# A change to a kernel

A Trainium2 kernel in raw Bass. Each change is traced through the code before it is run; then its result is given, and at the end why.

## The inputs

From the reference program:

~~~python
kernel_name = 'mk_recurrent_d1_jaxref_r4_39b83b'
_drawn_inputs = setup_inputs
def setup_inputs(seed: int=0):
    np.random.seed(seed)
    _w = jnp.asarray
    def _L0_attn_setup():
        import jax, jax.numpy as jnp
        import numpy as np
        import math
        DIM = 256
        HEADS = 16
        HEAD_DIM = DIM // HEADS
        B, N = (1, 1024)
        key = jax.random.key(seed)
        k1, k2, k3, k4 = jax.random.split(key, 4)
        content = jax.random.normal(k1, (B, N, DIM), dtype=jnp.float32)
        Wq = jnp.eye(DIM, dtype=jnp.float32) + 0.02 * jax.random.normal(k2, (DIM, DIM), dtype=jnp.float32)
        Wk = jnp.eye(DIM, dtype=jnp.float32) + 0.02 * jax.random.normal(k3, (DIM, DIM), dtype=jnp.float32)
        Wv = jnp.eye(DIM, dtype=jnp.float32) + 0.02 * jax.random.normal(k4, (DIM, DIM), dtype=jnp.float32)
        return {'content': content, 'Wq': Wq, 'Wk': Wk, 'Wv': Wv}
    _L0_attn_in = _L0_attn_setup()
    def _L0_ffn_setup():
        import jax, jax.numpy as jnp
        import numpy as np
        BLOCK = 16
        _GRID = jnp.array([0.0, 0.5, 1.0, 1.5, 2.0, 3.0, 4.0, 6.0], dtype=jnp.float32)
        _MID = jnp.array([0.25, 0.75, 1.25, 1.75, 2.5, 3.5, 5.0], dtype=jnp.float32)
        def fp4_quant_dequant(x):
            shape = x.shape
            xb = x.reshape(shape[:-1] + (shape[-1] // BLOCK, BLOCK))
            scale = jnp.max(jnp.abs(xb), axis=-1, keepdims=True) / 6.0
            scale = jnp.maximum(scale, jnp.float32(1e-12))
            xn = xb / scale
            idx = jnp.searchsorted(_MID, jnp.abs(xn))
            q = _GRID[idx] * jnp.sign(xn) * scale
            return q.reshape(shape)
        def fp4_linear(x, w):
            xq = fp4_quant_dequant(x)
            wq = fp4_quant_dequant(w)
            return jnp.einsum('bsk,nk->bsn', xq, wq)
        key = jax.random.key(seed)
        k1, k2, k3, k4 = jax.random.split(key, 4)
        H, I = (256, 704)
        x = jax.random.normal(k1, (4, 1024, H), dtype=jnp.float32)
        w_gate = jax.random.normal(k2, (I, H), dtype=jnp.float32) * 0.02
        w_up = jax.random.normal(k3, (I, H), dtype=jnp.float32) * 0.02
        w_down = jax.random.normal(k4, (H, I), dtype=jnp.float32) * 0.02
        return {'x': x, 'w_gate': w_gate, 'w_up': w_up, 'w_down': w_down}
    _L0_ffn_in = _L0_ffn_setup()
    _d = {'L0_attn_content': _L0_attn_in['content'], 'L0_attn_Wq': _L0_attn_in['Wq'], 'L0_attn_Wk': _L0_attn_in['Wk'], 'L0_attn_Wv': _L0_attn_in['Wv'], 'L0_ffn_w_gate': _L0_ffn_in['w_gate'], 'L0_ffn_w_up': _L0_ffn_in['w_up'], 'L0_ffn_w_down': _L0_ffn_in['w_down']}
    _x0 = _d['L0_attn_content']
    _d['L0_attn_content'] = jax.random.normal(jax.random.fold_in(jax.random.key(seed), 1), (4, 2048, 256), dtype=_x0.dtype)
    del _x0
    return _d
def setup_inputs(seed=0):
    import zlib
    import numpy as np
    out = dict(_drawn_inputs(seed))
    spreads = {}
    factors = {'L0_attn_Wq': 8.0,
     'L0_attn_Wk': 8.0,
     'L0_attn_Wv': 8.0,
     'L0_ffn_w_gate': 8.0,
     'L0_ffn_w_up': 8.0,
     'L0_ffn_w_down': 8.0}
    for name, (base, spread) in spreads.items():
        noise = np.random.default_rng([zlib.crc32(name.encode()), seed]).standard_normal(out[name].shape)
        drawn = base * np.exp(spread * noise) if base else spread * noise
        out[name] = jnp.asarray(drawn.astype(out[name].dtype))
    for name, factor in factors.items():
        out[name] = (out[name] * factor).astype(out[name].dtype)
    return out
~~~

## The kernel

This version passes the check below. Parts that the changes do not touch are left out, as marked.

~~~python
from contextlib import ExitStack
import concourse.bass as bass
from concourse import mybir
ALU = mybir.AluOpType
ACT = mybir.ActivationFunctionType
AX = mybir.AxisListType
F32 = mybir.dt.float32
BF16 = mybir.dt.bfloat16
I32 = mybir.dt.int32
P = 128
HEADS = 16
QB = 16
# ... lines 13 to 23 left out
        self.QT = self.N // P
        self.HD = self.D // HEADS
# ... lines 26 to 29 left out
        self.BH = self.B * HEADS
# ... lines 31 to 34 left out
def prepare(nc, s, t, dram):
    with ExitStack() as ctx:
        def sb(name, shape, dt):
            return ctx.enter_context(nc.sbuf_tensor(name, shape, dt))
        def sem(name):
            return ctx.enter_context(nc.semaphore(name))
# ... lines 41 to 51 left out
        turned = [ctx.enter_context(nc.psum_tensor(f"w_turned{i}", [P, 8 * P], F32)) for i in range(4)]
# ... lines 53 to 68 left out
        def _(sp):
# ... lines 70 to 81 left out
        def _(pool):
# ... lines 83 to 91 left out
        def _(dve):
# ... lines 93 to 109 left out
            for b in range(s.B):
                dve.wait_ge(x_loaded[b], 16)
                for i in range(b * s.QT, (b + 1) * s.QT):
                    last = dve.bn_stats(stats[:, i, :], t["xg"][:, i * D:(i + 1) * D])
# ... lines 114 to 138 left out
        def _(pe):
            pe.wait_ge(ident_step, 4)
            pe.wait_ge(w_quantised, 1)
            for n, (kind, a, c, src) in enumerate(turns()):
                if n >= 4:
                    pe.wait_ge(w_copied, n - 3)
                for r in range(FFC):
                    rows = P if r < FFC - 1 else FFR
                    if kind == "in":
                        last = pe.transpose(turned[n % 4][:, r * P:(r + 1) * P], src[:, r, c * P:(c + 1) * P], t["ident"][:])
                    else:
                        last = pe.transpose(turned[n % 4][0:rows, r * P:(r + 1) * P], src[:, a, r * P:r * P + rows], t["ident"][:])
                last.then_inc(w_turned, 1)
        @block.scalar
        def _(act):
# ... lines 154 to 164 left out
def project(nc, s, t, dram):
    with ExitStack() as ctx:
        def sb(name, shape, dt):
            return ctx.enter_context(nc.sbuf_tensor(name, shape, dt))
        def sem(name):
            return ctx.enter_context(nc.semaphore(name))
        D, DC, HD = s.D, s.DC, s.HD
        TG = 4
        W = TG * P
# ... lines 174 to 179 left out
        ps_x = ctx.enter_context(nc.psum_tensor("ps_x", [P, DC * W], F32))
        ps_qk = [ctx.enter_context(nc.psum_tensor(f"ps_qk{i}", [P, DC * W], F32)) for i in range(2)]
        ps_v = ctx.enter_context(nc.psum_tensor("ps_v", [P, TG * D], F32))
# ... lines 183 to 197 left out
        def _(dve):
# ... lines 199 to 204 left out
            with dve.Fori(0, STEPS // 2) as i:
                for p in range(2):
                    g = 2 * i + p
                    dve.wait_ge(xT_turned, g)
                    for k in range(TG):
                        tile = g * TG + k
                        last = dve.tensor_scalar(xn[:, p, k * D:(k + 1) * D], t["xg"][:, bass.ds(tile * D, D)],
# ... lines 212 to 224 left out
        def _(pe):
            pe.sem_inc(xT_turned, 1)
            pe.sem_inc(v_ready, 1)
            with pe.Fori(0, STEPS // 2) as i:
                for p in range(2):
# ... lines 230 to 232 left out
                    for c in range(DC):
                        for k in range(TG):
                            last = pe.transpose(ps_x[:, c * W + k * P:c * W + (k + 1) * P],
# ... lines 236 to 238 left out
                    for w in range(2):
                        pe.wait_ge(rest_ready, 2 * g + w)
                        for m in range(DC):
                            for c in range(DC):
                                last = pe.matmul(ps_qk[w][:, m * W:(m + 1) * W], t["w_qkv"][:, w, c, m * P:(m + 1) * P],
# ... lines 244 to 246 left out
                    for k in range(TG):
                        for c in range(DC):
                            last = pe.matmul(ps_v[:, k * D:(k + 1) * D], xnT[:, p, c, k * P:(k + 1) * P],
# ... lines 250 to 252 left out
        def _(act):
# ... lines 254 to 268 left out
        def _(pool):
# ... lines 270 to 278 left out
        def _(sp):
# ... lines 280 to 293 left out
def feed_forward(nc, s, t, dram):
    with ExitStack() as ctx:
        def sb(name, shape, dt):
            return ctx.enter_context(nc.sbuf_tensor(name, shape, dt))
        def sem(name):
            return ctx.enter_context(nc.semaphore(name))
        D, DC, FF, FFC, FFR, HALF = s.D, s.DC, s.FF, s.FFC, s.FFR, s.HALF
# ... lines 301 to 317 left out
        ps_x = ctx.enter_context(nc.psum_tensor("ps_fx", [P, 512], F32))
        ps_h = ctx.enter_context(nc.psum_tensor("ps_fh", [P, 8 * P], F32))
        ps_o = ctx.enter_context(nc.psum_tensor("ps_fo", [P, 512], F32))
# ... lines 321 to 340 left out
        def _(dve):
# ... lines 342 to 354 left out
            def steps_of_x(i, p):
# ... lines 356 to 358 left out
                dve.tensor_scalar(xmagic[:, p], xmagic[:, p], 1.0, HALF_STEP, ALU.max, ALU.mult).then_inc(x_magic, 1)
            def hidden(i, p):
# ... lines 361 to 363 left out
                dve.tensor_tensor(h[:, p].rearrange("p (a n) -> p a n", a=2), ps_up[:, :, 0:HALF],
                                  gated[:, p].rearrange("p (a n) -> p a n", a=2), ALU.mult).then_inc(h_chain, 1)
# ... lines 366 to 368 left out
                dve.tensor_scalar(hsc[:, p, 1], hsc[:, p, 0], 1.0 / 6.0, SCALE_FLOOR, ALU.mult, ALU.max).then_inc(h_chain, 1)
                dve.wait_ge(h_chain, H0 + HC * i + 3)
                dve.reciprocal(hsc[:, p, 2], hsc[:, p, 1]).then_inc(h_chain, 1)
                dve.wait_ge(h_chain, H0 + HC * i + 4)
                dve.tensor_scalar(hsc[:, p, 2], hsc[:, p, 2], TIES_DOWN, None, ALU.mult).then_inc(h_chain, 1)
            def steps_of_h(i, p):
# ... lines 375 to 377 left out
                dve.tensor_scalar(hmagic[:, p], hmagic[:, p], 1.0, HALF_STEP, ALU.max, ALU.mult).then_inc(h_magic, 1)
            def result(i, p):
                dve.wait_ge(out_silu, i + 1)
                dve.tensor_scalar(t["xg"][:, bass.ds(i * D, D)], g_out[:, p], 1.0, None, ALU.mult).then_inc(g_step, 1)
            def step(i, p, x=True, h=True, o=True):
                if x:
                    normalise(i + 1, 1 - p)
                if h:
                    hidden(i, p)
                if x:
                    steps_of_x(i + 1, 1 - p)
                if o:
                    result(i - 1, 1 - p)
                if h:
                    steps_of_h(i, p)
            dve.sem_inc(h_chain, H0)
            step(-1, 1, h=False, o=False)
            step(0, 0, o=False)
            with dve.Fori(0, T // 2 - 1) as j:
                for p in (1, 0):
                    step(2 * j + (1 if p else 2), p)
            step(T - 1, 1, x=False)
            step(T, 0, x=False, h=False)
        @block.gpsimd
        def _(pool):
            def scale_x(i, p):
                pool.wait_ge(x_chain, XC * i + XC)
                pool.tensor_tensor(split_blocks(xv[:, p]), split_blocks(xn[:, p]), per_block(xsc[:, p, 2]), ALU.mult).then_inc(x_scaled, 1)
            def round_x(i, p):
                pool.wait_ge(x_magic, 2 * i + 2)
                pool.tensor_tensor(xv[:, p], xv[:, p], xmagic[:, p], ALU.add).then_inc(xq_step, 1)
# ... lines 409 to 412 left out
                pool.tensor_tensor(split_blocks(xq[:, p]), split_blocks(xv[:, p]), per_block(xsc[:, p, 1]), ALU.mult).then_inc(xq_step, 1)
            def scale_h(i, p):
                pool.wait_ge(h_chain, H0 + HC * i + HC)
                pool.tensor_tensor(split_blocks(h[:, p]), split_blocks(h[:, p]), per_block(hsc[:, p, 2]), ALU.mult).then_inc(h_scaled, 1)
            def round_h(i, p):
                pool.wait_ge(h_magic, 2 * i + 2)
                pool.tensor_tensor(h[:, p], h[:, p], hmagic[:, p], ALU.add).then_inc(hq_step, 1)
# ... lines 420 to 423 left out
                pool.tensor_tensor(split_blocks(hq[:, p]), split_blocks(h[:, p]), per_block(hsc[:, p, 1]), ALU.mult).then_inc(hq_step, 1)
            def step(i, p, x=True, h=True, o=True):
                if x:
                    scale_x(i + 1, 1 - p)
                if x:
                    round_x(i + 1, 1 - p)
                if h:
                    scale_h(i, p)
                if h:
                    round_h(i, p)
# ... lines 434 to 436 left out
            step(-1, 1, h=False, o=False)
            step(0, 0, o=False)
            with pool.Fori(0, T // 2 - 1) as j:
                for p in (1, 0):
                    step(2 * j + (1 if p else 2), p)
            step(T - 1, 1, x=False)
            step(T, 0, x=False, h=False)
        @block.tensor
        def _(pe):
            def turn_x(i, p):
                pe.wait_ge(xq_step, 3 * i + 9)
                pe.wait_ge(xqT_ready, i)
                for c in range(DC):
                    last = pe.transpose(ps_x[:, c * P:(c + 1) * P], xq[:, p, c * P:(c + 1) * P], t["ident"][:])
                last.then_inc(xq_turned, 1)
            def gate_up(i, p):
                pe.wait_ge(xqT_ready, i + 1)
                pe.wait_ge(h_chain, HC * i)
                for w, ps in enumerate((ps_gate, ps_up)):
                    for a in range(2):
                        for c in range(DC):
                            last = pe.matmul(ps[:, a, 0:HALF], xqT[:, p, c * P:(c + 1) * P],
                                             t["w_in"][:, c, (2 * w + a) * HALF:(2 * w + a + 1) * HALF],
                                             start=(c == 0), stop=(c == DC - 1))
                    last.then_inc(up_done, 1)
            def turn_h(i, p):
                pe.wait_ge(hq_step, 3 * i + 9)
                pe.wait_ge(hqT_ready, 2 * i)
                for c in range(FFC):
                    rows = P if c < FFC - 1 else FFR
                    last = pe.transpose(ps_h[0:rows, c * P:(c + 1) * P], hq[:, p, c * P:c * P + rows], t["ident"][:])
                last.then_inc(hq_turned, 1)
            def down(i, p):
                pe.wait_ge(hqT_ready, 2 * i + 2)
                pe.wait_ge(out_silu, i)
                for c in range(FFC):
                    rows = P if c < FFC - 1 else FFR
                    last = pe.matmul(ps_o[:, 0:D], hqT[0:rows, p, c, :], t["w_out"][0:rows, c, :],
                                     start=(c == 0), stop=(c == FFC - 1))
                last.then_inc(out_done, 1)
            def step(i, p, x=True, h=True, o=True):
                if x:
                    turn_x(i + 1, 1 - p)
                if o:
                    turn_h(i - 1, 1 - p)
                if o:
                    down(i - 1, 1 - p)
                if x:
                    gate_up(i + 1, 1 - p)
            pe.sem_inc(xq_turned, 2)
            pe.sem_inc(hq_turned, 2)
            step(-1, 1, h=False, o=False)
            step(0, 0, o=False)
            with pe.Fori(0, T // 2 - 1) as j:
                for p in (1, 0):
                    step(2 * j + (1 if p else 2), p)
            step(T - 1, 1, x=False)
            step(T, 0, x=False, h=False)
        @block.scalar
        def _(act):
            def copy_x(i, p):
                act.wait_ge(xq_turned, i + 3)
                act.wait_ge(up_done, 2 * i)
                act.activation(xqT[:, p], ps_x[:, 0:D], ACT.Copy).then_inc(xqT_ready, 1)
            def gate(i, p):
                act.wait_ge(up_done, 2 * i + 1)
                act.wait_ge(h_chain, HC * i)
                act.activation(gated[:, p].rearrange("p (a n) -> p a n", a=2), ps_gate[:, :, 0:HALF], ACT.Silu).then_inc(gate_silu, 1)
            def copy_h(i, p):
                act.wait_ge(hq_turned, i + 3)
                act.wait_ge(out_done, i)
                act.activation(hqT[:, p, 0:FFC - 1, :], ps_h[:, 0:(FFC - 1) * P].rearrange("p (c n) -> p c n", n=P), ACT.Copy).then_inc(hqT_ready, 1)
                act.activation(hqT[0:FFR, p, FFC - 1, :], ps_h[0:FFR, (FFC - 1) * P:FFC * P], ACT.Copy).then_inc(hqT_ready, 1)
            def result(i, p):
                act.wait_ge(out_done, i + 1)
                act.wait_ge(g_step, i)
                act.activation(g_out[:, p], ps_o[:, 0:D], ACT.Silu).then_inc(out_silu, 1)
            def step(i, p, x=True, h=True, o=True):
                if o:
                    copy_h(i - 1, 1 - p)
                if x:
                    copy_x(i + 1, 1 - p)
                if o:
                    result(i - 1, 1 - p)
                if x:
                    gate(i + 1, 1 - p)
            step(-1, 1, h=False, o=False)
            step(0, 0, o=False)
            with act.Fori(0, T // 2 - 1) as j:
                for p in (1, 0):
                    step(2 * j + (1 if p else 2), p)
            step(T - 1, 1, x=False)
            step(T, 0, x=False, h=False)
def attention(nc, s, t, dram):
    with ExitStack() as ctx:
        def sb(name, shape, dt):
            return ctx.enter_context(nc.sbuf_tensor(name, shape, dt))
        def sem(name):
            return ctx.enter_context(nc.semaphore(name))
        N, QT, HD, BH, D = s.N, s.QT, s.HD, s.BH, s.D
        PR = 6 * HD
        BANK = 512
        BANKS = N // BANK
# ... lines 540 to 546 stand in the diff
        v = sb("v", [P, BUFS, QT, 32], F32)
        negmax = sb("negmax", [P, BUFS, BANKS, QT], F32)
        negall = sb("negall", [P, BUFS, QT], F32)
        nrest = sb("nrest", [P, QT], F32)
        nparts = sb("nparts", [P, P // QT, QT], BF16)
# ... lines 552 to 558 stand in the diff
        zeros = sb("zeros", [P, QT], F32)
        ones_17 = sb("ones_17", [P, 32], F32)
# ... lines 561 to 566 stand in the diff
        ps_o = ctx.enter_context(nc.psum_tensor("ps_o", [P, BANK], F32))
        order_of_tiles = [0, 1, 4, 15, 5, 14, 6, 13, 7, 12, 8, 11, 9, 10, 2, 3]
        units = []
        for q in order_of_tiles:
            free = (q + 1) * P // BANK
            b = 0
            while b < BANKS:
                n = 2 if b % 2 == 0 and b + 2 <= free else 1
                units.append((q, b, n))
                b += n
        U = len(units)
        def first_behind(u):
            q, b, n = units[u]
            return max((q + 1) * P, b * BANK)
        sums = [first_behind(u) < (units[u][1] + units[u][2]) * BANK for u in range(U)]
        NSUM = sum(sums)
        def owner(u):
            _, b, n = units[u]
            for back in range(u - 1, u - 1 - U, -1):
                _, b2, n2 = units[back % U]
                if b2 < b + n and b < b2 + n2:
                    return back % U, back < 0
# ... lines 589 to 618 stand in the diff
        scanned = sem("scanned")
        max_ready = sem("max_ready")
        sum_ready = sem("sum_ready")
        negall_ready = sem("negall_ready")
# ... lines 623 to 628 stand in the diff
        applied = sem("applied")
        o_copied = sem("o_copied")
        behind_step = sem("behind_step")
# ... lines 632 to 647 stand in the diff
            def load(i, n):
                b, h = i // HEADS, i % HEADS
                cols, toks = bass.ds(h * HD, HD), bass.ds(b * N, N)
                for r, (q_part, k_part) in enumerate(((0, 0), (0, 1), (0, 2), (1, 0), (1, 1), (2, 0))):
                    for dst, w, part in ((qT[n], 0, q_part), (kT[n], 1, k_part)):
                        sp.dma_start(dst[r * HD:(r + 1) * HD, :], dram["qk"][w, part, cols, toks]).then_inc(loaded[n], 16)
# ... lines 654 to 676 stand in the diff
            pool.memset(zeros[:], 0.0).then_inc(consts, 1)
            pool.memset(causal[:], 1.0).then_inc(consts, 1)
            pool.memset(ones_17[:], 0.0).then_inc(consts, 1)
            pool.memset(nparts[:], 0.0).then_inc(consts, 1)
            pool.wait_ge(consts, CONSTS - 1)
            pool.memset(ones_17[:, HD + 1:HD + 2], 1.0)
            pool.affine_select(out=causal[:, 0], in_=causal[:, 0], compare_op=ALU.is_ge, fill=0.0, base=0,
                               pattern=[[1, P]], channel_multiplier=-1)
            pool.affine_select(out=causal[:, 1], in_=causal[:, 1], compare_op=ALU.is_gt, fill=0.0, base=0,
                               pattern=[[-1, P]], channel_multiplier=1).then_inc(consts, 1)
            pool.wait_ge(consts, CONSTS)
            def split(i, n):
# ... lines 689 to 695 stand in the diff
                pool.wait_ge(split_step, at + 2)
# ... lines 697 to 782 stand in the diff
                        pe.wait_ge(max_ready, U * h + o + 1)
                for a in range(b, b + banks):
# ... lines 785 to 805 stand in the diff
                    slot = j // CG + (1 if g <= diagonal else 0)
# ... lines 807 to 848 stand in the diff
                act.wait_ge(max_ready, U * i + u + 1)
# ... lines 850 to 887 stand in the diff
            LAG = 1
            steps(act, step)
def finish(nc, s, t, dram):
    with ExitStack() as ctx:
        W = s.QT * s.D
        x = ctx.enter_context(nc.sbuf_tensor("x_again", [P, 2, W], F32))
        x_loaded = [ctx.enter_context(nc.semaphore(f"x_again_loaded{p}")) for p in range(2)]
        added = ctx.enter_context(nc.semaphore("added"))
        out_stored = ctx.enter_context(nc.semaphore("out_stored"))
        block = ctx.enter_context(nc.Block())
        @block.sync
        def _(sp):
            for b in range(s.B):
                if b >= 2:
                    sp.wait_ge(added, b - 1)
                sp.dma_start(x[:, b % 2].rearrange("p (i d) -> p i d", d=s.D),
                             dram["x"][b].rearrange("(i p) d -> p i d", p=P)).then_inc(x_loaded[b % 2], 16)
        @block.vector
        def _(dve):
            for b in range(s.B):
                dve.wait_ge(x_loaded[b % 2], 16 * (b // 2 + 1))
                part = t["xg"][:, b * W:(b + 1) * W]
                dve.tensor_tensor(part, part, x[:, b % 2], ALU.add).then_inc(added, 1)
        @block.scalar
        def _(act):
            for b in range(s.B):
# ... lines 914 to 917 left out
def causal_attention_times_fp4_ffn(nc, x, wq, wk, wv, w_gate, w_up, w_down, out):
    s = Shapes(x, w_gate)
    dram = {
        "x": x, "w_qkv": (wq, wk, wv), "w_gate": w_gate, "w_up": w_up, "w_down": w_down, "out": out,
        "qk": nc.dram_tensor("qk_parts", [2, 3, s.D, s.TOKENS], BF16, kind="Internal").ap(),
        "v": nc.dram_tensor("v_rows", [s.B, HEADS, P, s.QT * 32], F32, kind="Internal").ap(),
    }
    with ExitStack() as ctx:
        def sb(name, shape, dt):
            return ctx.enter_context(nc.sbuf_tensor(name, shape, dt))
        t = {
            "xg": sb("xg", [P, s.TILES * s.D + s.D], F32),
            "ident": sb("ident", [P, P], F32), "ident_bf": sb("ident_bf", [P, P], BF16),
# ... lines 931 to 942 left out
def kernel(**inputs):
# ... lines 944 to 949 left out
    for name in _INS:
        a = _np.ascontiguousarray(inputs[name])
        arrays[f"in_{name}_dram"] = a
        args.append(nc.dram_tensor(f"in_{name}_dram", a.shape, _mybir.dt.from_np(a.dtype), kind="ExternalInput").ap())
    shape = inputs["L0_attn_content"].shape
    args.append(nc.dram_tensor("out_0_dram", shape, _mybir.dt.float32, kind="ExternalOutput").ap())
# ... lines 956 to 958 left out
~~~

## The check

Each version is built for the chip and then run in the instruction-level simulator with its race detector on. The run must end, and the outputs must be finite and agree with the reference within bounds. A version can fail by a data race, a semaphore race, a deadlock, NaN or inf, wrong values, a read of memory that it has not written, or a refusal by the build. The simulator fills memory that was never written with NaN and refuses most reads of bytes that still belong to an earlier tile.

## Change 1, to the kernel above

~~~diff
--- before.py
+++ after.py
@@ -540,7 +540,7 @@
         CG = 4
         SLOTS = QT // CG
         BUFS = 3
-        PROW = 3
+        PROW = 4
         TB = 3
         qT = [sb(f"qT{n}", [PR + 3, N], BF16) for n in range(BUFS)]
         kT = [sb(f"kT{n}", [PR + 3, N], BF16) for n in range(BUFS)]
@@ -552,7 +552,7 @@
         nrows = sb("nrows", [3 * QT, P], BF16)
         behind = sb("behind", [P, BUFS, BANKS, QT], F32)
         lower = sb("lower", [P, BANKS, QT], F32)
-        bsum = sb("bsum", [P, BANKS, QT], F32)
+        bsum = sb("bsum", [P, 2, QT], F32)
         probs = sb("probs", [P, PROW, QT, P], F32)
         masked = sb("masked", [P, PROW, 2, P], F32)
         causal = sb("causal", [P, 2, P], F32)
@@ -561,6 +561,7 @@
         o_sb = sb("o_sb", [P, BANK], F32)
         r_sb = sb("r_sb", [P, SLOTS, CG, 18], F32)
         den = sb("den", [P, SLOTS, CG], F32)
+        den_behind = sb("den_behind", [P, BUFS, QT], F32)
         y = sb("y", [P, SLOTS, CG, HD], F32)
         ps_scan = ctx.enter_context(nc.psum_tensor("ps_scan", [P, BANKS * BANK], F32))
         ps_t = [ctx.enter_context(nc.psum_tensor(f"ps_t{n}", [P, BANK], F32)) for n in range(TB)]
@@ -589,30 +590,56 @@
         chunks = [(j, a, min(4, QT - a)) for j in range(QT) for a in range(j, QT, 4)]
         K = len(chunks)
         last_chunk = [max(k for k in range(K) if chunks[k][0] == j) for j in range(QT)]
-        TK = K + 2
-        assert TK % TB == 0
-        ROWS_AT, FROM, TO = 3, 9, U - 8
+        FROM, ROWS_AT = 10, 3
         order = []
-        k = 0
+        after = {}
+        for j in range(QT):
+            after.setdefault(last_chunk[j] + TB, []).append(("apply", j))
+        after.setdefault(K + 4, []).append(("copy", 0))
+        after.setdefault(K + 7, []).append(("turn", 0))
+        after.setdefault(K + 9, []).append(("result", 0))
+        after.setdefault(K + 12, []).append(("inverse", 0))
+        after.setdefault(K + 15, []).append(("gate", 0))
         for u in range(U):
-            order.append(("unit", u))
+            order.append(("unit", u, 0))
             if u == ROWS_AT:
-                order.append(("rows", 0))
-            while k < K and k < (u + 1 - FROM) * K / (TO - FROM):
-                for j in range(QT):
-                    if last_chunk[j] == k - TB:
-                        order.append(("apply", j))
-                order.append(("chunk", k))
-                k += 1
-            if u == TO + 1:
-                order += [("apply", j) for j in range(QT) if last_chunk[j] >= K - TB]
-            if u == TO + 2:
-                order.append(("copy", 0))
-            if u == TO + 4:
-                order.append(("turn", 0))
-            if u == TO + 6:
-                order.append(("result", 0))
-        assert k == K
+                order.append(("rows", 0, 1))
+            for k in range(-K, K):
+                if u <= FROM + k * U / K < u + 1:
+                    now, back = (k, 1) if k >= 0 else (k + K, 2)
+                    order += [(what, j, back) for what, j in after.get(now, [])]
+                    if back == 1:
+                        order += [(what, j, 2) for what, j in after.get(now + K, [])]
+                    order.append(("chunk", now, back))
+        assert sum(x[0] == "chunk" for x in order) == K and sum(x[0] == "apply" for x in order) == QT
+        assert [x[0] for x in order].count("result") == 1
+        full = [x for x in order if x[0] in ("rows", "chunk", "turn")]
+        FRONT = [x for x in full if x[2] == 1]
+        TAIL = [x for x in full if x[2] == 2]
+        TK = len(full)
+        assert TK % TB == 0 and full[-TB:] == FRONT[-TB:]
+        def turn(step, what, k, back):
+            known = isinstance(step, int)
+            seq = FRONT if known and step == 1 else TAIL if known and step == BH + 1 else full
+            at = seq.index((what, k, back))
+            own = sum(x[0] != "turn" for x in seq[:at])
+            if known and step == 1:
+                return at, own, at % TB
+            return (len(FRONT) + TK * (step - 2) + at, len(FRONT) + (TK - 1) * (step - 2) + own,
+                    (len(FRONT) + at) % TB)
+        def turn_before(step, what, k, back):
+            known = isinstance(step, int)
+            seq = FRONT if known and step == 1 else TAIL if known and step == BH + 1 else full
+            at = seq.index((what, k, back)) - TB
+            if at >= 0:
+                other, at_step = seq[at], step
+            elif known and step == 1:
+                return None
+            else:
+                other, at_step = full[at], step - 1
+                if known and step == 2:
+                    other = FRONT[at]
+            return other[0], turn(at_step, *other)[1]
         LOADS = 13
         loaded = [sem(f"loaded{n}") for n in range(BUFS)]
         consts = sem("consts")
@@ -623,6 +650,7 @@
         split_step = sem("split_step")
         turned = sem("turned")
         turn_read = sem("turn_read")
+        result_read = sem("result_read")
         rows_set = [sem(f"rows_set{n}") for n in range(BUFS)]
         lower_ready = sem("lower_ready")
         mask_ready = sem("mask_ready")
@@ -632,16 +660,25 @@
         y_step = sem("y_step")
         inverse_ready = sem("inverse_ready")
         NS, NB, NY = 5, 3, 5
-        A0 = QT + 1
         CONSTS = 7 + BUFS
         def start(eng, semaphore, value):
             eng.sem_inc(semaphore, value)
+        def wait(eng, semaphore, value):
+            if not isinstance(value, int) or value > 0:
+                eng.wait_ge(semaphore, value)
+        def exists(head):
+            return not isinstance(head, int) or 0 <= head < BH
+        LOOPS = (BH - 2) // BUFS
         def steps(eng, step):
-            step(0, 0, 1, None, apply=False)
-            with eng.Fori(0, (BH - 1) // BUFS) as j:
+            def known(i):
+                step(i, i % BUFS, [(i - b) // BUFS + 1 for b in range(3)])
+            known(0)
+            known(1)
+            with eng.Fori(0, LOOPS) as j:
                 for n in range(BUFS):
-                    step(BUFS * j + n + 1, (n + 1) % BUFS, j + (n + 1) // BUFS + 1, j + 1)
-            step(BH, BH % BUFS, None, (BH - 1) // BUFS + 1, scan=False)
+                    step(BUFS * j + n + 2, (n + 2) % BUFS, [j + (n + 2 - b) // BUFS + 1 for b in range(3)])
+            for i in range(BUFS * LOOPS + 2, BH + 2):
+                known(i)
         block = ctx.enter_context(nc.Block())
         @block.sync
         def _(sp):
@@ -654,23 +691,21 @@
                 sp.dma_start(v[:, n], dram["v"][bass.ds(b, 1), bass.ds(h, 1), :, :]
                              .rearrange("a b p (t e) -> (a b p) t e", e=32)).then_inc(loaded[n], 16)
             def rows(i, n):
-                sp.wait_ge(turn_read, TB + TK * i + 1)
+                sp.wait_ge(turn_read, turn(i + 1, "rows", 0, 1)[1] + 1)
                 for part in range(3):
                     sp.dma_start(qT[n][PR + part:PR + part + 1, :].rearrange("o (t q) -> o t q", q=P),
                                  nrows[part * QT:(part + 1) * QT, :]).then_inc(rows_set[n], 16)
-            for n in range(BUFS):
-                start(sp, rows_set[n], 1)
+            def step(i, n, uses):
+                if exists(i - 1):
+                    rows(i - 1, (n - 1) % BUFS)
+                if exists(i + 1):
+                    wait(sp, applied, QT * (i - 1))
+                    load(i + 1, (n + 1) % BUFS)
             load(0, 0)
-            with sp.Fori(0, (BH - 1) // BUFS) as j:
-                for n in range(BUFS):
-                    i = BUFS * j + n + 1
-                    sp.wait_ge(applied, A0 + QT * (i - 2))
-                    load(i, (n + 1) % BUFS)
-                    rows(i - 1, n)
-            rows(BH - 1, (BH - 1) % BUFS)
+            steps(sp, step)
         @block.gpsimd
         def _(pool):
-            start(pool, behind_step, 2 * NB)
+            start(pool, behind_step, 1)
             start(pool, y_step, NY)
             pool.memset(behind[:], 0.0).then_inc(consts, 1)
             pool.memset(negmax[:], 1e30).then_inc(consts, 1)
@@ -689,7 +724,7 @@
                 at = NS * i
                 neg = negall[:, n, :]
                 pool.wait_ge(negall_ready, i + 1)
-                pool.wait_ge(turned, TK * i + 1)
+                wait(pool, lower_ready, i)
                 pool.tensor_tensor(nparts[:, 0, :], neg, zeros[:], ALU.add).then_inc(split_step, 1)
                 pool.wait_ge(split_step, at + 1)
                 pool.tensor_tensor(nrest[:], neg, nparts[:, 0, :], ALU.subtract).then_inc(split_step, 1)
@@ -697,86 +732,91 @@
                 pool.tensor_tensor(nparts[:, 1, :], nrest[:], zeros[:], ALU.add).then_inc(split_step, 1)
                 pool.wait_ge(split_step, at + 3)
                 pool.tensor_tensor(nparts[:, 2, :], nrest[:], nparts[:, 1, :], ALU.subtract).then_inc(split_step, 1)
-                pool.wait_ge(behind_step, NB * i + 2 * NB)
+                pool.wait_ge(behind_step, NB * i + 1)
                 pool.tensor_tensor(lower[:], neg.unsqueeze(1).to_broadcast([P, BANKS, QT]), negmax[:, n], ALU.subtract).then_inc(split_step, 1)
-            def mask(i, j):
-                first = min(k for k in range(K) if chunks[k][0] == j)
-                pool.wait_ge(turn_read, TB + TK * (i - 1) + 1 + first + 1)
-                pool.wait_ge(applied, A0 + QT * (i - 1) + j - PROW + 1)
+            def mask(i, k, back):
+                j, head = chunks[k][0], i - back
+                pool.wait_ge(turn_read, turn(i, "chunk", k, back)[1] + 1)
+                wait(pool, applied, QT * head + j - PROW + 1)
                 for a in range(2):
-                    pool.tensor_tensor(masked[:, j % PROW, a, :], probs[:, j % PROW, j, :], causal[:, a], ALU.mult).then_inc(mask_ready, 1)
+                    pool.tensor_tensor(masked[:, j % PROW, a, :],
+                                       probs[:, j % PROW, j, :], causal[:, a], ALU.mult).then_inc(mask_ready, 1)
             def sums_behind(i, n):
                 pool.wait_ge(lower_ready, i + 1)
-                at = 2 * NB + NB * i
-                pool.tensor_tensor(bsum[:], lower[:], behind[:, n], ALU.mult).then_inc(behind_step, 1)
+                at = 1 + NB * i
+                pool.tensor_tensor(behind[:, n], lower[:], behind[:, n], ALU.mult).then_inc(behind_step, 1)
                 pool.wait_ge(behind_step, at + 1)
-                pool.tensor_tensor(bsum[:, 0:2], bsum[:, 0:2], bsum[:, 2:4], ALU.add).then_inc(behind_step, 1)
+                pool.tensor_tensor(bsum[:], behind[:, n, 0:2], behind[:, n, 2:4], ALU.add).then_inc(behind_step, 1)
                 pool.wait_ge(behind_step, at + 2)
-                pool.tensor_tensor(bsum[:, 0], bsum[:, 0], bsum[:, 1], ALU.add).then_inc(behind_step, 1)
-            def result(i):
+                pool.tensor_tensor(den_behind[:, n], bsum[:, 0], bsum[:, 1], ALU.add).then_inc(behind_step, 1)
+            def result(i, n):
                 at = NY * i + NY
-                pool.wait_ge(turn_read, TB + TK * (i + 1))
-                pool.tensor_tensor(den[:], r_sb[:, :, :, HD], bsum[:, 0].rearrange("p (s g) -> p s g", g=CG), ALU.add).then_inc(y_step, 1)
+                pool.wait_ge(result_read, i + 1)
+                pool.tensor_tensor(den[:], r_sb[:, :, :, HD], den_behind[:, n].rearrange("p (s g) -> p s g", g=CG), ALU.add).then_inc(y_step, 1)
                 pool.wait_ge(y_step, at + 1)
                 pool.tensor_tensor(den[:, :, 1:CG], den[:, :, 1:CG], r_sb[:, :, 0:CG - 1, HD + 1], ALU.add).then_inc(y_step, 1)
                 pool.wait_ge(y_step, at + 2)
                 pool.tensor_tensor(den[:, :, 0], den[:, :, 0], r_sb[:, :, CG - 1, HD + 1], ALU.add).then_inc(y_step, 1)
+            def gate(i):
+                at = NY * i + NY
                 pool.wait_ge(inverse_ready, i + 1)
                 pool.tensor_tensor(y[:], r_sb[:, :, :, 0:HD], den[:].unsqueeze(3).to_broadcast([P, SLOTS, CG, HD]), ALU.mult).then_inc(y_step, 1)
                 cols = t["xg"][:, bass.ds((i // HEADS) * (QT * D) + (i % HEADS) * HD, QT * D)] \
                     .rearrange("p (t d) -> p t d", d=D)[:, :, 0:HD]
                 pool.wait_ge(y_step, at + 4)
                 pool.tensor_tensor(cols, y[:].rearrange("p s g d -> p (s g) d"), cols, ALU.mult).then_inc(y_step, 1)
-            def step(i, n, uses, before, scan=True, apply=True):
-                if not apply:
-                    return
-                m = (n - 1) % BUFS
-                for what, k in order:
+            def step(i, n, uses):
+                for what, k, back in order:
+                    if not exists(i - back):
+                        continue
                     if what == "rows":
-                        split(i - 1, m)
+                        split(i - 1, (n - 1) % BUFS)
+                        sums_behind(i - 1, (n - 1) % BUFS)
                     elif what == "chunk" and chunks[k][0] == chunks[k][1]:
-                        mask(i, chunks[k][0])
-                        if k == 0:
-                            sums_behind(i - 1, m)
+                        mask(i, k, back)
                     elif what == "result":
-                        result(i - 1)
+                        result(i - 2, (n - 2) % BUFS)
+                    elif what == "gate":
+                        gate(i - 2)
             steps(pool, step)
         @block.vector
         def _(dve):
-            def step(i, n, uses, before, scan=True, apply=True):
-                m = (n - 1) % BUFS
-                for what, k in order:
-                    if what == "unit" and scan:
+            def step(i, n, uses):
+                for what, k, back in order:
+                    if not exists(i - back):
+                        continue
+                    if what == "unit":
                         q, b, banks = units[k]
-                        if k == 0 and not isinstance(i, int):
-                            dve.wait_ge(behind_step, NB * i)
+                        if k == 0:
+                            wait(dve, behind_step, NB * (i - 2) + 1)
                         dve.wait_ge(scanned, U * i + k + 1)
                         dve.tensor_reduce(negmax[:, n, b, q:q + 1], ps_scan[:, b * BANK:(b + banks) * BANK], AX.X, ALU.max,
                                           negate=True).then_inc(max_ready, 1)
-                    elif what == "result" and apply:
-                        dve.wait_ge(turned, TK + TK * i)
-                        dve.wait_ge(y_step, NY * (i - 1) + 4)
-                        dve.tensor_copy(r_sb[:], ps_t[(TK - 1) % TB][:].rearrange("p (s g r) -> p s g r", s=SLOTS, g=CG)[:, :, :, 0:18]).then_inc(turn_read, 1)
-                if apply:
-                    dve.wait_ge(y_step, NY * i + 3)
-                    dve.reciprocal(den[:], den[:]).then_inc(inverse_ready, 1)
-                if scan:
+                    elif what == "result":
+                        number, _, bank = turn(i, "turn", 0, 2)
+                        dve.wait_ge(turned, number + 1)
+                        dve.wait_ge(y_step, NY * (i - 2) + 4)
+                        dve.tensor_copy(r_sb[:], ps_t[bank][:].rearrange("p (s g r) -> p s g r", s=SLOTS, g=CG)[:, :, :, 0:18]).then_inc(result_read, 1)
+                    elif what == "inverse":
+                        inverse(i - 2)
+                if exists(i):
                     dve.wait_ge(max_ready, U * (i + 1))
                     dve.tensor_reduce(negall[:, n], negmax[:, n].rearrange("p b t -> p t b"), AX.X, ALU.min).then_inc(negall_ready, 1)
+            def inverse(head):
+                dve.wait_ge(y_step, NY * head + NY + 3)
+                dve.reciprocal(den[:], den[:]).then_inc(inverse_ready, 1)
             for n in range(BUFS):
                 dve.memset(kT[n][PR:PR + 3, :], 1.0).then_inc(consts, 1)
             dve.wait_ge(consts, CONSTS)
             steps(dve, step)
         @block.tensor
         def _(pe):
-            start(pe, applied, A0)
-            start(pe, turned, TK)
             pe.wait_ge(consts, CONSTS)
             def scan_unit(i, n, u):
                 q, b, banks = units[u]
                 o, of_head_before = owner(u)
-                if not (of_head_before and isinstance(i, int) and i == 0):
-                    h = i - 1 if of_head_before else i
+                h = i - 1 if of_head_before else i
+                if exists(h):
                     if sums[o]:
                         pe.wait_ge(sum_ready, NSUM * h + sum(sums[:o + 1]))
                     else:
@@ -785,21 +825,32 @@
                     last = pe.matmul(ps_scan[:, a * BANK:(a + 1) * BANK], qT[n][0:PR, q * P:(q + 1) * P],
                                      kT[n][0:PR, a * BANK:(a + 1) * BANK], start=True, stop=True)
                 last.then_inc(scanned, 1)
+            def take_bank(i, what, k, back):
+                before = turn_before(i, what, k, back)
+                if before and before[0] == "turn":
+                    pe.wait_ge(result_read, i - 1)
+                elif before:
+                    pe.wait_ge(turn_read, before[1] + 1)
+                return ps_t[turn(i, what, k, back)[2]]
             def maxima_rows(i):
                 pe.wait_ge(split_step, NS * (i - 1) + 4)
-                pe.wait_ge(turn_read, TK * (i - 1) + 1)
-                pe.transpose(ps_t[0][:].bitcast(BF16)[:, 0:P],
-                             nparts[:].rearrange("p k t -> p (k t)"), t["ident_bf"][:]).then_inc(turned, 1)
-            def chunk_scores(i, m, k):
+                bank = take_bank(i, "rows", 0, 1)
+                pe.transpose(bank[:].bitcast(BF16)[:, 0:P], nparts[:].rearrange("p k t -> p (k t)"),
+                             t["ident_bf"][:]).then_inc(turned, 1)
+            def chunk_scores(i, m, k, back):
                 j, a, tiles = chunks[k]
-                e = 1 + k
-                pe.wait_ge(turn_read, TK * (i - 1) + e + 1)
-                pe.matmul(ps_t[e % TB][:, 0:tiles * P], kT[m][:, j * P:(j + 1) * P],
+                bank = take_bank(i, "chunk", k, back)
+                pe.matmul(bank[:, 0:tiles * P], kT[m][:, j * P:(j + 1) * P],
                           qT[m][:, a * P:(a + tiles) * P], start=True, stop=True).then_inc(turned, 1)
-            def apply_row(i, m, j):
-                pe.wait_ge(turn_read, TB + TK * (i - 1) + 1 + last_chunk[j] + 1)
+            def apply_row(i, m, j, back):
+                head, k = i - back, last_chunk[j]
+                if ("chunk", k, back) in order:
+                    number = turn(i, "chunk", k, back)[1]
+                else:
+                    number = turn(i - 1, "chunk", k, back - 1)[1]
+                pe.wait_ge(turn_read, number + 1)
                 if j == 0:
-                    pe.wait_ge(o_copied, i)
+                    wait(pe, o_copied, head)
                 row = probs[:, j % PROW].rearrange("p (s g) q -> p s g q", g=CG)
                 diagonal, beside = j % CG, (j - 1) % CG
                 for g in range(CG):
@@ -807,42 +858,40 @@
                     if slot < SLOTS:
                         last = pe.matmul(ps_o[32 * g:32 * g + 32, slot * P:SLOTS * P], v[:, m, j, :], row[:, slot:SLOTS, g, :],
                                          start=(j == 0), stop=False, skip_group_check=True)
-                pe.wait_ge(mask_ready, 2 * QT * (i - 1) + 2 * j + 2)
+                pe.wait_ge(mask_ready, 2 * QT * head + 2 * j + 2)
                 at = slice((j // CG) * P, (j // CG + 1) * P)
                 pe.matmul(ps_o[32 * diagonal:32 * diagonal + 32, at], v[:, m, j, :], masked[:, j % PROW, 0, :],
                           start=False, stop=True, skip_group_check=True)
                 pe.matmul(ps_o[32 * beside:32 * beside + 32, at], ones_17[:], masked[:, j % PROW, 1, :],
                           start=False, stop=True, skip_group_check=True).then_inc(applied, 1)
             def turn_result(i):
-                pe.wait_ge(o_copied, i + 1)
-                pe.wait_ge(turn_read, TK * (i - 1) + TK)
+                pe.wait_ge(o_copied, i - 1)
+                bank = take_bank(i, "turn", 0, 2)
                 for a in range(SLOTS):
-                    last = pe.transpose(ps_t[(TK - 1) % TB][:, a * P:(a + 1) * P], o_sb[:, a * P:(a + 1) * P], t["ident"][:])
+                    last = pe.transpose(bank[:, a * P:(a + 1) * P], o_sb[:, a * P:(a + 1) * P], t["ident"][:])
                 last.then_inc(turned, 1)
-            def step(i, n, uses, before, scan=True, apply=True):
-                m = (n - 1) % BUFS
-                if scan:
-                    pe.wait_ge(loaded[n], 16 * LOADS * uses)
-                for what, k in order:
-                    if what == "unit" and scan:
+            def step(i, n, uses):
+                if exists(i):
+                    pe.wait_ge(loaded[n], 16 * LOADS * uses[0])
+                for what, k, back in order:
+                    m = (n - back) % BUFS
+                    if not exists(i - back):
+                        continue
+                    if what == "unit":
                         scan_unit(i, n, k)
-                    if not apply:
-                        continue
-                    if what == "rows":
+                    elif what == "rows":
                         maxima_rows(i)
                     elif what == "chunk":
                         if k == 0:
-                            pe.wait_ge(rows_set[m], 48 * before + 1)
-                        chunk_scores(i, m, k)
+                            pe.wait_ge(rows_set[m], 48 * uses[1])
+                        chunk_scores(i, m, k, back)
                     elif what == "apply":
-                        apply_row(i, m, k)
+                        apply_row(i, m, k, back)
                     elif what == "turn":
                         turn_result(i)
             steps(pe, step)
         @block.scalar
         def _(act):
-            start(act, turn_read, TB)
-            start(act, o_copied, 1)
             act.wait_ge(consts, CONSTS)
             def sum_behind(i, n, u):
                 q, b, banks = units[u]
@@ -850,38 +899,38 @@
                 part = ps_scan[:, first_behind(u):(b + banks) * BANK]
                 act.activation(part, part, ACT.Exp, bias=negmax[:, n, b, q:q + 1],
                                accum_out=behind[:, n, b, q:q + 1]).then_inc(sum_ready, 1)
-            def copy_rows(i, m):
-                act.wait_ge(turned, TK + TK * (i - 1) + 1)
-                act.activation(nrows[:], ps_t[0][:].bitcast(BF16)[0:3 * QT, 0:P], ACT.Copy).then_inc(turn_read, 1)
+            def copy_rows(i):
+                number, _, bank = turn(i, "rows", 0, 1)
+                act.wait_ge(turned, number + 1)
+                act.activation(nrows[:], ps_t[bank][:].bitcast(BF16)[0:3 * QT, 0:P], ACT.Copy).then_inc(turn_read, 1)
                 act.wait_ge(split_step, NS * i)
                 act.activation(lower[:], lower[:], ACT.Exp).then_inc(lower_ready, 1)
-            def exponentials(i, k):
+            def exponentials(i, k, back):
                 j, a, tiles = chunks[k]
-                e = 1 + k
-                act.wait_ge(turned, TK + TK * (i - 1) + e + 1)
+                number, _, bank = turn(i, "chunk", k, back)
+                act.wait_ge(turned, number + 1)
                 if a == j:
-                    act.wait_ge(applied, A0 + QT * (i - 1) + j - PROW + 1)
+                    wait(act, applied, QT * (i - back) + j - PROW + 1)
                 act.activation(probs[:, j % PROW, a:a + tiles, :].rearrange("p t q -> p (t q)"),
-                               ps_t[e % TB][:, 0:tiles * P], ACT.Exp).then_inc(turn_read, 1)
-            def step(i, n, uses, before, scan=True, apply=True):
-                m = (n - 1) % BUFS
-                if scan and not isinstance(i, int):
-                    act.wait_ge(behind_step, NB * i)
-                for what, k in order:
-                    if what == "unit" and scan and k >= LAG and sums[k - LAG]:
+                               ps_t[bank][:, 0:tiles * P], ACT.Exp).then_inc(turn_read, 1)
+            def step(i, n, uses):
+                if exists(i):
+                    wait(act, behind_step, NB * (i - 2) + 1)
+                for what, k, back in order:
+                    if not exists(i - back):
+                        continue
+                    if what == "unit" and k >= LAG and sums[k - LAG]:
                         sum_behind(i, n, k - LAG)
-                    if not apply:
-                        continue
-                    if what == "rows":
-                        far = (n - 2) % BUFS
-                        act.wait_ge(rows_set[far], 48 * (before - (1 if far == BUFS - 1 else 0)) + 1)
-                        copy_rows(i, m)
+                    elif what == "rows":
+                        if exists(i - 2):
+                            act.wait_ge(rows_set[(n - 2) % BUFS], 48 * uses[2])
+                        copy_rows(i)
                     elif what == "chunk":
-                        exponentials(i, k)
+                        exponentials(i, k, back)
                     elif what == "copy":
-                        act.wait_ge(applied, A0 + QT * i)
+                        act.wait_ge(applied, QT * (i - 1))
                         act.activation(o_sb[:], ps_o[:], ACT.Copy).then_inc(o_copied, 1)
-                if scan:
+                if exists(i):
                     for u in range(U - LAG, U):
                         if sums[u]:
                             sum_behind(i, n, u)
~~~

### Trace

1. Hunks in order.
 - `PROW` 3→4 (probs, masked); `bsum` [P,4,QT]→[P,2,QT]; new `den_behind` [P,BUFS,QT].
 - `order` rebuilt with three-field entries (what, index, back). `turn` and `turn_before` give serial number, `turn_read` number and `ps_t` bank.
 - New semaphore `result_read`; the `A0` offset goes; `wait` skips known non-positive values; `steps` runs 0, 1, a loop, then the rest to BH+1.
 - SP: `rows` and `load` move into `steps`.
 - Pool: start value of `behind_step` is 1; `split` waits on `lower_ready`; `sums_behind` is rewritten and called at rows; `result` and `gate` are separate.
 - DVE: `inverse` is placed in the order, result goes through `result_read`.
 - PE: `take_bank`; start increments on `applied` and `turned` go.
 - ACT: banks come from `turn`; start increments on `turn_read` and `o_copied` go.

2. Sizes: BH = 64, QT = 16, BANKS = 4. Units: q 0..6 give 4, q 7..14 give 3, q 15 gives 2, so U = 54. Chunks: 4·(4+3+2+1) = 40 = K. Chunk k sits at 10 + 1.35k; inside [0,54) that is k = −7 (0.55) to 32 (53.2), 40 values. So chunks 33..39 have back 2 and 0..32 have back 1. With rows and turn, TK = 42, divisible by 3; FRONT has 34 entries and TAIL 8. The last three of `full` are chunks 30, 31, 32, all back 1, so the asserts hold.

3. Applies stand at `last_chunk[j] + 3`: 6,10,14,18,21,24,27,30,32 (rows 0..8, back 1); 34,36,38,39 (rows 9..12, back 2); 40,41,42 (rows 13..15, back 2, at k = 0,1,2). Sixteen in all. Copy is at k = 4, turn 7, result 9, inverse 12, gate 15, all back 2.

4. Is `turn` right on the first loop trip, where step 2 is symbolic and its predecessor used FRONT? Row 9 at step 2 asks for `turn(i - 1, "chunk", 31, 1)`. Chunk 31 is index 40 of `full`: number 34 − 42 + 40 = 32, own 34 − 41 + 39 = 32. In FRONT it is index 32 with own 32. Equal. Chunks 30 and 32 lie after the turn too and shift alike, so `turn_before` across that boundary agrees.

5. Banks: step 1 uses at % 3, later steps (34 + at) % 3. Step 2's first turn takes bank 1; its predecessor, chunk 30 at FRONT index 31, used bank 1. The stride of 42 keeps banks fixed. Step 65 uses TAIL with base 34 + 42·63, matching 63 full steps (2..64). Its turn, index 7, follows chunk 37, index 4.

6. Could PE overwrite the result's bank while DVE reads it? The sequence is turn, chunks 7, 8, 9. Chunk 9 has `before[0] == "turn"` and waits `result_read` ≥ i − 1, which head i−2's copy supplies. In step 1 chunk 9's predecessor is chunk 6, with no turn. PE, ACT and DVE therefore meet no open bank, and `turn_read` now counts only rows and chunks, 41 a step, as `own` does.

7. Loop and slots: LOOPS = 20, steps 2..61, then 62..65 known. `uses` gives (i − b)//3 + 1 in both forms. Symbolic waits at i = 2: `behind_step` ≥ 1 (the start), row 11 of head 0 needs `applied` ≥ 8, row 0 of head 1 needs 13; none is negative.

8. Row reuse with four slots: chunk j's first exponential waits `QT * head + j - 3`, that is, row j−4 applied. First chunks: row 13 at 37 needs row 9, applied at 34; row 14 at 38 needs row 10 at 36; row 15 at 39 needs row 11 at 38; next head's row 0 needs row 12 at 39; its row 1 at chunk 4 needs row 13 at 40. Every needed apply stands earlier. `masked` uses the same count, and apply waits `mask_ready`, so Pool's read of probs also precedes reuse.

9. Does some engine wait on something later in the order? At rows, Pool runs `split`, then blocks on `lower_ready`; PE's `maxima_rows` needs split 4 and, through `take_bank`, an earlier `turn_read`; ACT's `copy_rows` needs that turn and split 5, plus the DMA of head i−2, which SP issued a step earlier. PE chunk 0 needs `rows_set`, issued by SP before its load wait. Copy (k=4) needs row 15 (k=2); turn needs the copy; result needs the turn; Pool result, DVE inverse, Pool gate follow. ACT's lagged `sum_behind(u-1)` needs DVE unit u−1, and DVE's entries there need only earlier ones. The order is a topological one; no cycle.

10. SP `load(i + 1)` overwrites head i−2's slot after `applied` ≥ 16(i−1). All its scans, scores and applies are then done, since MATMULs start and complete in program order, as the Trainium skill's TensorE page states. Loads 0, 1, 2 hit fresh slots; load 3 waits for 16.

11. `behind` is now multiplied in place: are its never-summed zeros kept? Unit entries have lower = exp(neg − negmax) ≤ 1, uncovered ones exp of about −1e30 = 0; 0 times either is 0. Summed entries are rewritten by `accum_out` for head i only after ACT waits `NB * (i - 2) + 1`, which is head i−3's three increments above the start. DVE waits the same before `negmax`. Values hold.

12. `nparts` against PE's earlier transpose: `lower_ready` ≥ i comes from an ACT instruction after its `turned` wait for those rows, so the transpose is over. `lower` is rewritten after `behind_step` ≥ 3i + 1, past all earlier sums.

13. `den_behind` in the final step: step 65 has no `split`, so no direct `behind_step` wait covers head 63. Is the read ordered? Step 64's sums precede Pool masks, whose `mask_ready` leads through applied, o_copied, turned and `result_read` back to Pool. The skill's PSUM page calls the GpSimd queue strict FIFO, so a mask's increment also covers the sums before it. Ordered.

14. `den`, `y`, `r_sb`: DVE's copy waits `NY * (i - 2) + 4`, which is head i−3's product (5(i−3)+5+4); Pool's `result` follows `result_read`; `inverse` waits at+3, which includes the prior head's fifth increment. `o_sb`: PE's earlier turn precedes later applies that ACT waits for. `ps_o` row 0 waits `o_copied` ≥ head.

15. Growth is 8192 + 1024 + 192 − 128 = 9280 bytes a partition. Printed attention buffers come to about 76 KB, `xg` 66,560, visible weights near 24 KB: far below roughly 208 KiB even with the omitted names. New operands are Pool on SBUF and DVE/ACT on PSUM, all legal; PSUM stays 4+3+1 banks.

16. No fault survives. The riskiest access is the result's `ps_t` bank being refilled by chunk 9, closed by `pe.wait_ge(result_read, i - 1)`; next is head 63's `den_behind`, closed by the chain of step 13. The forecast is a pass, with residual doubt over the long symbolic schedule.

Verdict before the run: it passes the check (chance of passing: 84 in 100).

### Result

The version passed the check.

## Why change 1 passed

A near version deadlocked:

~~~text
DeadlockException: Deadlock detected!
simulate(): machine quiescent with 10 timeline(s) still parked — deadlock:
  Core 0: PE waits for DVE, DVE waits for PE.
  The program has branches, so an instruction said to be still to come may never run.
  Core 0: PE is stuck at I-4556 (Matmult, kernel.py:840): result_read (Sem155) is 0 and must be >= 1. DVE I-3040 (TensorCopy, kernel.py:794) would add 1, but comes 3 instructions after I-3029, where DVE is stuck; 6 more instructions would add to it.
[cut]
~~~

From that version to this one (the hunks that bear on the fault; 6 others are left out):

~~~diff
--- before.py
+++ after.py
@@ -597,5 +598,7 @@
         after.setdefault(K + 4, []).append(("copy", 0))
         after.setdefault(K + 7, []).append(("turn", 0))
-        after.setdefault(K + 10, []).append(("result", 0))
+        after.setdefault(K + 9, []).append(("result", 0))
+        after.setdefault(K + 12, []).append(("inverse", 0))
+        after.setdefault(K + 15, []).append(("gate", 0))
         for u in range(U):
             order.append(("unit", u, 0))
~~~

The tightest point is the bank lent to the result. In a full step the turns run `turn`, chunk 7, chunk 8, chunk 9. With `TB = 3`, chunk 9 takes the bank of `turn`, so PE waits `result_read` ≥ i − 1 there. That wait is safe only if DVE's result copy needs no PE instruction issued after chunk 9.

`after.setdefault(K + 9, []).append(("result", 0))` keeps it so. Chunk 9 sits at 10 + 9·1.35 = 22.15, and the result entry comes just before it, after unit 22. PE has already issued that unit's scan.

The near version had `K + 10`. Chunk 10 sits at 23.5, so DVE met unit 23 before the result copy. PE was held at chunk 9, before unit 23's scan, so `scanned` could not advance.

The message fits: the PE Matmult I-4556 wants `result_read` ≥ 1, which is i = 2, and the TensorCopy I-3040 that would add it lies 3 instructions past I-3029, where DVE is stuck. I-3029's operation is not printed; likely it is unit 23's reduce. The 6 further adders fit three copies in the loop plus steps 62 to 65, seven in all.

The rule comes from the code's waits and in-order instruction streams; the message confirms the cycle.

On a chip. No chip run of this version is shown, and a pass in the simulator leaves that open.

The trace in hindsight. The forecast was right. Step 6 came nearest to the deciding point: it found that chunk 9 reuses the turn's bank and waits on `result_read`. It treated this as an overwrite risk only. Step 9 concluded "no cycle" without placing the result against chunk 9 and unit 23 on DVE, the order that the printed hunk mends; its conclusion holds, with that link unproved. The pass settles, in the simulator, step 16's doubt over the symbolic schedule. Step 15's space estimate rested partly on left-out allocations, and the build accepted the kernel.

To carry over. When a static schedule rotates PSUM banks and one bank's reader runs on an engine that also waits for later matmuls, check that the reader's entry stands before the entry that reclaims the bank, or else that its engine meets no wait on a later matmul between the two.
